# A change to a kernel

A Trainium2 kernel in raw Bass. Each change is traced through the code before it is run; then its result is given, and at the end why.

## The inputs

From the reference program:

~~~python
kernel_name = 'mk_xattn_ffn_d1_seqx_r4_d366f7'
~~~

The reference program's inputs, by name, type and shape:

~~~text
x: float32 [2, 1024, 256]
ctx_1024: float32 [2, 77, 256]
L0_xattn_ln_m_g: float32 [256]
L0_xattn_ln_m_b: float32 [256]
L0_xattn_ln_l_g: float32 [256]
L0_xattn_ln_l_b: float32 [256]
L0_xattn_Wq: float32 [256, 1024]
L0_xattn_Wkv: float32 [256, 2048]
L0_xattn_Wout: float32 [1024, 256]
L0_ffn_group_centroids: float32 [8, 256]
L0_ffn_expert_centroids: float32 [32, 256]
L0_ffn_bias: float32 [32]
L0_ffn_wg: float32 [32, 256, 512]
L0_ffn_wu: float32 [32, 256, 512]
L0_ffn_wd: float32 [32, 512, 256]
L0_ffn_sg: float32 [256, 512]
L0_ffn_su: float32 [256, 512]
L0_ffn_sd: float32 [512, 256]
~~~

## The kernel

This version passes the check below. Parts that the changes do not touch are left out, as marked.

~~~python
from contextlib import ExitStack
import concourse.bass as bass
from concourse import mybir
F32 = mybir.dt.float32
F32R = mybir.dt.float32r
I32 = mybir.dt.int32
U32 = mybir.dt.uint32
ALU = mybir.AluOpType
ACT = mybir.ActivationFunctionType
AX = mybir.AxisListType
P = 128
class Chain:
    def __init__(self, eng, sem):
        self.eng, self.sem, self.n = eng, sem, 0
    def done(self, ins):
        self.n += 1
        ins.then_inc(self.sem, 1)
    def wait(self):
        self.eng.wait_ge(self.sem, self.n)
QUADS = 4
KEY_TILES = 9
PROJECT = [("k", 0), ("k", 1), ("q", 0), ("q", 1), ("k", 2)]
def attention_plan():
    def projections(b, before=None):
        events = []
        for n, (kind, i) in enumerate(PROJECT):
            events.append((kind, b, i))
            if before is not None:
                events += [("av", before, part) for part in ((0, 1), (2, 3), (4, 5), (6,), (7, 8))[n]]
        q0 = b * QUADS
        events += [("v", b, 0), ("max", q0, 0), ("v", b, 1), ("max", q0, 1)]
        if before is not None:
            events.append(("norm", before))
        events += [("v", b, 2), ("max", q0, 2), ("max", q0, 3)]
        if before == 2 * QUADS - 1:
            events += [("out", before, 0), ("out", before, 1)]
        return events
    loop = []
    for b in range(2):
        q0 = b * QUADS
        if b:
            loop += [(ev, 0) for ev in projections(b, q0 - 1)]
        loop.append((("row", q0), 0))
        for q in range(q0, q0 + QUADS):
            for kt in range(KEY_TILES):
                loop.append((("st", q, kt), 0))
                if q > q0:
                    loop.append((("av", q - 1, kt), 0))
                if q + 1 < q0 + QUADS:
                    if kt in (0, 1, 3, 5):
                        loop.append((("max", q + 1, (0, 1, 3, 5).index(kt)), 0))
                    if kt == 7:
                        loop.append((("row", q + 1), 0))
                if kt == 0 and q >= q0 + 2:
                    loop.append((("norm", q - 2), 0))
                if q == q0 + 3 and kt in (4, 6):
                    loop.append((("out", q - 2, kt // 2 - 2), 0))
                if q == q0 and b and kt in (4, 6):
                    loop.append((("out", q - 1, kt // 2 - 2), 0))
                if q == 7 and kt == 6:
                    loop.append((("w", 0), 1))
        loop.append((("norm", q0 + 2), 0))
    last = 2 * QUADS - 1
    loop += [(ev, 0 if ev[1] == last else 1) for ev in projections(0, last)]
    before = [("w", 0)] + projections(0)
    ring = [ev for ev in before if ev[0] in ("k", "q", "v")] + [("out", last, 0), ("out", last, 1)]
    ring += [ev for ev, ahead in loop if ev[0] in ("k", "q", "v", "row", "out") and ev not in ring]
    return [(ev, 0) for ev in before], loop, ring
def xattn_moe(nc, x, ctx_in, ln_m_g, ln_m_b, ln_l_g, ln_l_b, Wq, Wkv, Wout, group_c, expert_c, e_bias,
              wg, wu, wd, sg, su, sd, out):
    B, S, D = x.shape
    CT = ctx_in.shape[1]
    INNER = Wq.shape[1]
    DH = 64
    H = INNER // DH
    HP = H // 2
    DT = D // P
    QT_N = S // P
    NT = B * QT_N
    NTOK = B * S
    KEYS = S + CT
    KT_N = QT_N + 1
    G, E = group_c.shape[0], expert_c.shape[0]
    TOPG, TOPK = G // 2, 4
    PER_G = E // G
    HID = wg.shape[2]
    HT = HID // P
    CAP = max(1, int(NTOK / E * TOPK * 1.25))
    CTL = -(-CAP // P)
    CROWS = -(-CAP // CTL)
    CAP_TILES = [(c, min(CROWS, CAP - c)) for c in range(0, CAP, CROWS)]
    SLOTS = E * CAP
    ROWS = NTOK + CAP
    EPS = 1e-5
    GE = G + E
    JOBS_A = B * DT * 2 + DT
    BEFORE, LOOP, RING = attention_plan()
    LAST = [item for item in LOOP if item[1] == 0]
    JOBS_HP = len(RING)
    J_CEN = JOBS_A + 8
    J_HT = JOBS_A + HP * JOBS_HP + 2
    assert DT == 2 and KT_N == KEY_TILES
    J_SHARED = J_HT + NT // 4 * DT
    J_EXPERT = J_SHARED + NT
    assert JOBS_A % 2 == JOBS_HP % 2 == J_SHARED % 2 == J_EXPERT % 2 == 0
    NCHUNK = NTOK // 512
    HI_HP = 10
    WPIECES = 4
    tbl = nc.dram_tensor("slot_table", [SLOTS + NTOK * TOPK, 2], I32, kind="Internal").ap()
    hrows = nc.dram_tensor("h_rows", [ROWS, D], F32, kind="Internal").ap()
    acc = nc.dram_tensor("acc_rows", [ROWS, D], F32, kind="Internal").ap()
    with ExitStack() as stack:
        def sb(name, shape, dt=F32):
            return stack.enter_context(nc.sbuf_tensor(name, shape, dt))
        def sem(name):
            return stack.enter_context(nc.semaphore(name))
# ... lines 117 to 122 left out
        W = DT * HID
        R_KV, R_REST = 2 * DT * B * KEYS, 6 * W + 2 * HT * 512
        arena_r = sb("arena_r", [P, R_KV + R_REST], F32R)
        arena = sb("arena", [P, max(6 * W + 4 * CTL * D + 4 * D + 4 * 512, 2 * KT_N * (512 + P) + DT * 3 * P + 2 * 512)])
        def carver(mem, start=0):
            at = [start]
            def carve(words, pattern=None, **dims):
                at[0] += words
                part = mem[:, at[0] - words:at[0]]
                return part.rearrange(pattern, **dims) if pattern else part
            return carve
# ... lines 134 to 149 left out
        hid_hi, hid_lo = (carve(HT * 512, "p (k n) -> p k n", k=HT) for _ in range(2))
# ... lines 151 to 156 left out
        def gate_up(w, i):
            return w[:, i * W:(i + 1) * W].rearrange("p (k n) -> p k n", k=DT)
        def down_of(w):
            return w[:, 2 * W:3 * W].rearrange("p (k n) -> p k n", k=HT)
# ... lines 161 to 167 left out
        ident = sb("ident", [P, P])
# ... lines 169 to 175 left out
        cen = sb("cen", [GE, D])
        cstat = sb("cstat", [GE, 4])
        cT = sb("cT", [P, DT, GE])
# ... lines 179 to 193 left out
        before = sb("before", [P, NT, E])
# ... lines 195 to 197 left out
        slot = sb("slot", [P, NT, TOPK], I32)
# ... lines 199 to 201 left out
        ROWK = [slice(0, DH), slice(DH, P)]
        OTHER = [slice(DH, P), slice(0, DH)]
        MROW = [slice(DH, DH + 4), slice(0, 4)]
# ... lines 205 to 207 left out
        ps_m = stack.enter_context(nc.psum_tensor("ps_m", [P, 3, 512], F32))
        ps_st = stack.enter_context(nc.psum_tensor("ps_st", [P, 2, 512], F32))
        ps_o = stack.enter_context(nc.psum_tensor("ps_o", [P, 512], F32))
        ps_t = [stack.enter_context(nc.psum_tensor(f"ps_t{i}", [P, 512], F32)) for i in range(2)]
        scores_m = ps_m[:, :, :].rearrange("p a n -> p (a n)")
        ey_bank = (ps_o, ps_m[:, 2, :])
# ... lines 214 to 226 left out
        z_ready = sem("z_ready")
        job_ready = [sem(f"job_ready{i}") for i in range(2)]
        job_free = [sem(f"job_free{i}") for i in range(2)]
# ... lines 230 to 261 left out
        hid_done = sem("hid_done")
# ... lines 263 to 271 left out
        ey_ready = sem("ey_ready")
        ysb_ready = sem("ysb_ready")
        ysb_free = sem("ysb_free")
        add_out = sem("add_out")
        final_out = sem("final_out")
        def job_of(ev, last=False):
            j = JOBS_A + RING.index(ev)
            if ev[:2] == ("out", 2 * QUADS - 1):
                j += JOBS_HP - (8 if last else 0)
            return j
        def bank_free(eng, j, more=0):
            eng.wait_ge(job_free[j % 2], j // 2 + 1 + more)
        def job_done(eng, j, more=0):
            eng.wait_ge(job_free[j % 2], j // 2 + 2 + more)
        def job_filled(eng, j, more=0):
            eng.wait_ge(job_ready[j % 2], j // 2 + 1 + more)
        block = stack.enter_context(nc.Block())
# ... lines 289 to 306 left out
            def load_pair(hp):
                for i, (w, col) in enumerate(((Wq, 0), (Wkv, 0), (Wkv, INNER))):
                    sp.dma_start(w_hp[:, :, i, :],
                                 w[:, bass.ds(hp * P + col, P)].rearrange("(k p) n -> p k n", p=P))\
                      .then_inc(w_in, 16)
# ... lines 312 to 315 left out
            def load_weights(slot, gate, up, down):
                for i, w in enumerate((gate, up, down)):
                    sp.dma_start(w_raw[slot][:, i * W:(i + 1) * W].rearrange("p (k n) -> p k n", n=w.shape[-1]),
                                 w).then_inc(ew_in[slot], 16)
            def of_expert(w, e):
                return w[bass.ds(e, 1)].rearrange("o (k p) n -> p (o k) n", p=P)
# ... lines 322 to 336 left out
            def load_ids(dst, e, done):
                sp.dma_start(dst[0:CROWS, 0:CTL - 1, :],
                             tbl[bass.ds(e * CAP, (CTL - 1) * CROWS), :].rearrange("(c p) w -> p c w", p=CROWS))\
                  .then_inc(done, 16)
                lo, rows = CAP_TILES[-1]
                sp.dma_start(dst[0:rows, CTL - 1, :], tbl[bass.ds(e * CAP + lo, rows), :]).then_inc(done, 16)
            def feed(par, turn, weights):
                e = turn * 2 + par
                sp.wait_ge(job_ready[1], (J_EXPERT // 2 - 2 + 1) + e)
                load_ids(ids_g[:, par], e, idg_in[par])
                if weights:
                    sp.wait_ge(w_lo_done, e * WPIECES)
                    load_weights((par + 1) % 2, *(of_expert(w, e) for w in (wg, wu, wd)))
                sp.wait_ge(ysb_free, e + 1)
                load_ids(ids_s[:, par], e, ids_in[par])
# ... lines 352 to 360 left out
        def _(pool):
# ... lines 362 to 393 left out
                seq.wait()
            pool.sem_inc(pair_consts, 1)
            pool.sem_inc(ysb_free, 2)
            def attend(events, pair):
                for ev, ahead in events:
                    hp = pair + ahead
                    if ev[0] == "k" and ev[2] == 2:
                        b = ev[1]
                        pool.wait_ge(pair_hi, hp * HI_HP + (b + 1) * 5)
                        pool.sem_inc(pool_step, 1)
                        for h in range(2):
                            pool.dma_start(k2[h][ROWK[h], 0:KEYS], k1[h][ROWK[h], 0:KEYS])\
                                .then_inc(copies_in[b], 16)
                            pool.dma_start(q1[h][OTHER[h], :], q1[h][ROWK[h], :]).then_inc(copies_in[b], 16)
                    if ev[0] == "norm":
                        own = ROWK[ev[1] % 2]
                        pool.wait_ge(rinv_ready, hp * 8 + ev[1] + 1)
                        pool.tensor_tensor(oT[own, :], oT[own, :], rinv[own, :], ALU.mult).then_inc(o_normed, 1)
            attend(BEFORE, 0)
            with pool.Fori(0, HP - 1) as hp:
                attend(LOOP, hp)
            attend(LAST, HP - 1)
            pool.wait_ge(init_out, 48)
            pool.wait_ge(slots_ready, 1)
            for t in range(NT):
# ... lines 419 to 422 left out
            def gather(par, turn):
                pool.wait_ge(hrows_out, 16 * (NT // 4))
                pool.wait_ge(idg_in[par], turn * 32 + 32)
                pool.sem_inc(pool_step, 1)
                for c, (_, rows) in enumerate(CAP_TILES):
                    pool.indirect_dma_start(
                        out=xg[par][0:rows, c, :], out_offset=None, in_=hrows[:, :],
                        in_offset=bass.IndirectOffsetOnAxis(ap=ids_g[0:rows, par, c, 0:1].bitcast(U32), axis=0))\
                        .then_inc(rows_in[par], 16)
# ... lines 432 to 454 left out
        def _(pe):
# ... lines 456 to 478 left out
            def product(ps, pairs):
                for n, (a, m) in enumerate(pairs):
                    mm = pe.matmul(ps, a, m, start=(n == 0), stop=(n == len(pairs) - 1))
                return mm
            def split_pairs(a_hi, a_lo, m_hi, m_lo):
                return [(a_hi, m_hi), (a_hi, m_lo), (a_lo, m_hi)]
            pe.wait_ge(kv_split, B * DT)
            pe.wait_ge(pair_consts, 1)
            pe.wait_ge(ones_ready, 1)
            pe.wait_ge(wout_in, 16)
            def attend(events, pair, last=False):
                for ev, ahead in events:
                    kind, a = ev[0], ev[1]
                    hp = pair + ahead
                    more = hp * (JOBS_HP // 2)
                    if ev in RING:
                        jn = job_of(ev, last)
                        bank = ps_t[jn % 2]
                        bank_free(pe, jn, more)
                    if kind in "kq":
# ... lines 499 to 546 left out
                    if kind == "av":
                        kt = ev[2]
                        if kt == 0:
                            pe.wait_ge(o_free, hp * 8 + a + 1)
                            job_done(pe, job_of(("v", a // QUADS, 1)), more)
                            job_done(pe, job_of(("v", a // QUADS, 2)), more)
                        pe.wait_ge(exp_done, hp * 72 + a * KT_N + kt + 1 + 2)
                        rows = P if kt < QT_N else CT
                        mm = pe.matmul(ps_o[:, :], vals[0:rows, kt, a % 2, :], probsT[0:rows, a % 2, kt, :],
                                       start=(kt == 0), stop=(kt == KT_N - 1))
                        if kt == KT_N - 1:
                            mm.then_inc(o_ready, 1)
                    if kind == "out":
                        pe.wait_ge(o_normed, hp * 8 + a + 1)
                        for i in range(2):
                            c = (ev[2] * 2 + i) * P
                            mm = pe.matmul(bank[:, i * D:(i + 1) * D], oT[:, c:c + P],
                                           wout_sb[:, bass.ds(hp, 1), :].rearrange("p o n -> p (o n)"),
                                           start=True, stop=True)
                        mm.then_inc(job_ready[jn % 2], 1)
            pe.wait_ge(w_in, 48)
            attend(BEFORE, 0)
            pe.wait_ge(z_ready, B + 2)
            for k in range(DT):
                j = J_CEN + k
                bank_free(pe, j)
                pe.transpose(ps_t[j % 2][:, 0:GE], cen[:, k * P:(k + 1) * P], ident[0:GE, 0:GE])\
                  .then_inc(job_ready[j % 2], 1)
            with pe.Fori(0, HP - 1) as hp:
                attend(LOOP, hp)
            attend(LAST, HP - 1, last=True)
            j = J_HT
            def turn_h(g):
                nonlocal j
                pe.wait_ge(h_ready, g + 1)
                for k in range(DT):
                    bank_free(pe, j)
                    for i in range(4):
                        mm = pe.transpose(ps_t[j % 2][:, i * P:(i + 1) * P],
                                          h_sb[:, g * 4 + i, k * P:(k + 1) * P], ident[:, :])
                    mm.then_inc(job_ready[j % 2], 1)
                    j += 1
# ... lines 589 to 604 left out
            def up(slot, width, x_hi, x_lo, g0):
                for ht in range(HT):
                    pe.wait_ge(gu_free, g0 + ht + 1)
                    c = slice(ht * P, (ht + 1) * P)
                    for i, bank in enumerate((ps_m, ps_st)):
                        w_h, w_l = gate_up(ws_hi[slot], i), gate_up(ws_lo[slot], i)
                        mm = product(bank[:, ht % 2, 0:width],
                                     [p for k in range(DT)
                                      for p in split_pairs(w_h[:, k, c], w_l[:, k, c], x_hi(k), x_lo(k))])
                    mm.then_inc(gu_ready, 1)
            def down_pairs(slot, lo, rows):
                d_h, d_l = down_of(ws_hi[slot]), down_of(ws_lo[slot])
                return [p for k in range(HT)
                        for p in split_pairs(hid_hi[:, k, lo:lo + rows], hid_lo[:, k, lo:lo + rows],
                                             d_h[:, k, :], d_l[:, k, :])]
            pe.wait_ge(w_lo_done, WPIECES)
            with pe.Fori(0, NCHUNK) as c:
                up(0, 512, lambda k: hT_hi[:, k, bass.ds(c * 512, 512)],
                   lambda k: hT_lo[:, k, bass.ds(c * 512, 512)], c * HT)
                for i in range(4):
                    jj = J_SHARED + i
                    bank_free(pe, jj, c * 2)
                    if i == 0:
                        pe.wait_ge(hid_done, c * HT + HT + 2)
                    product(ps_t[jj % 2][:, 0:D], down_pairs(0, i * P, P)).then_inc(job_ready[jj % 2], 1)
            def turn_rows(par, turn):
                pe.wait_ge(rows_in[par], turn * (16 * CTL) + 16 * CTL)
                for k in range(DT):
                    jj = J_EXPERT + par * DT + k
                    bank_free(pe, jj, turn * DT)
                    for c, (lo, rows) in enumerate(CAP_TILES):
                        mm = pe.transpose(ps_t[jj % 2][:, lo:lo + rows], xg[par][0:rows, c, k * P:(k + 1) * P],
                                          ident[0:rows, 0:rows])
                    mm.then_inc(job_ready[jj % 2], 1)
            def expert_up(par, turn):
                e = turn * 2 + par
                pe.wait_ge(w_lo_done, e * WPIECES + 2 * WPIECES)
                for k in range(DT):
                    job_done(pe, J_EXPERT + par * DT + k, turn * DT)
                up((par + 1) % 2, CAP, lambda k: xe_hi[:, k, :], lambda k: xe_lo[:, k, :],
                   NCHUNK * HT + turn * (2 * HT) + par * HT)
            def expert_down(par, turn):
                y0 = turn * (2 * CTL) + par * CTL
                pe.wait_ge(hid_done, NCHUNK * HT + turn * (2 * HT) + par * HT + HT + 2)
                for c, (lo, rows) in enumerate(CAP_TILES):
                    pe.wait_ge(ysb_ready, y0 + c + 1)
                    product(ey_bank[(par * CTL + c) % 2][0:rows, 0:D], down_pairs((par + 1) % 2, lo, rows))\
                        .then_inc(ey_ready, 1)
            turn_rows(0, 0)
            with pe.Fori(0, E // 2 - 1) as i:
                expert_up(0, i)
# ... lines 656 to 667 left out
        def _(dve):
# ... lines 669 to 677 left out
            def spread(src, sts, lo, n, rows=P):
                for t in range(n):
                    seq.done(dve.bn_stats(sts[0:rows, t, :], src[0:rows, t, :]))
                seq.wait()
                for t in range(n):
                    ins = dve.bn_aggr(mv[0:rows, lo + t, :], sts[0:rows, t, :])
                    seq.done(ins)
                seq.wait()
            def normed(dst, src, lo, n, rows=P):
                seq.done(dve.reciprocal(rstd[0:rows, lo:lo + n], std[0:rows, lo:lo + n]))
                seq.wait()
                for t in range(n):
                    seq.done(dve.tensor_scalar(dst[0:rows, t, :], src[0:rows, t, :], mv[0:rows, lo + t, 0:1],
                                               rstd[0:rows, lo + t:lo + t + 1], ALU.subtract, ALU.mult))
                seq.wait()
# ... lines 693 to 745 left out
            seq.done(dve.memset(vals[:, :, :, :], 1.0))
            seq.wait()
            dve.sem_inc(ones_ready, 1)
            def attend(events, pair, last=False):
                for ev, ahead in events:
                    kind, a = ev[0], ev[1]
                    hp = pair + ahead
                    more = hp * (JOBS_HP // 2)
                    if ev in RING:
                        jn = job_of(ev, last)
                        bank, free = ps_t[jn % 2], job_free[jn % 2]
                    if kind == "w":
                        dve.wait_ge(w_hi_ready, hp + 1)
                        dve.tensor_tensor(w_lo[:, :, :, :], w_hp[:, :, 0:2, :], w_hi[:, :, :, :].bitcast(F32),
                                          ALU.subtract).then_inc(w_split, 1)
                    if kind in "kq":
                        lo, w = ((0, 512), (512, 512), (S, CT))[ev[2]]
                        dve.wait_ge(pair_hi, hp * HI_HP + a * 5 + PROJECT.index((kind, ev[2])) + 1)
                        for h in range(2):
                            if kind == "k":
                                ins = dve.tensor_tensor(k1[h][OTHER[h], lo:lo + w], bank[ROWK[h], 0:w],
                                                        k1[h][ROWK[h], lo:lo + w].bitcast(F32), ALU.subtract)
                            else:
                                ins = dve.scalar_tensor_tensor(q2[h][ROWK[h], lo:lo + w], bank[ROWK[h], 0:w],
                                                               DH ** -0.5, q1[h][ROWK[h], lo:lo + w].bitcast(F32),
                                                               ALU.mult, ALU.subtract)
                        ins.then_inc(free, 1)
                    if kind == "max":
                        dve.wait_ge(max_ready, hp * 32 + a * 4 + ev[2] + 1)
                        c = MROW[a % 2].start + ev[2]
                        dve.tensor_reduce(neg[a % 2][:, c:c + 1], scores_m[:, 0:KEYS], AX.X, ALU.max, negate=True)\
                           .then_inc(max_done, 1)
                    if kind == "row":
                        r = MROW[a % 2]
                        c = a % QUADS // 2 * 512
                        job_filled(dve, jn, more)
                        dve.tensor_tensor(q2[a % 2][r, c:c + 512], bank[r, :],
                                          mask4[r, :, :].rearrange("p a n -> p (a n)"), ALU.mult).then_inc(free, 1)
                    if kind == "norm":
                        own = ROWK[a % 2]
                        dve.wait_ge(o_free, hp * 8 + a + 2)
                        dve.reciprocal(rinv[own, :], rinv[own, :]).then_inc(rinv_ready, 1)
                    if kind == "out":
                        t = a // QUADS * QT_N + a % QUADS // 2 * 4 + ev[2] * 2
                        job_filled(dve, jn, more)
                        dve.tensor_tensor(x_sb[:, t:t + 2, :], x_sb[:, t:t + 2, :],
                                          bank[:, :].rearrange("p (t n) -> p t n", t=2), ALU.add).then_inc(free, 1)
            attend(BEFORE, 0)
            for k in range(DT):
                jj = J_CEN + k
                job_filled(dve, jj)
                dve.tensor_copy(cT[:, k, :], ps_t[jj % 2][:, 0:GE]).then_inc(job_free[jj % 2], 1)
            with dve.Fori(0, HP - 1) as hp:
                attend(LOOP, hp)
            attend(LAST, HP - 1, last=True)
            def weights_lo(slot, idx, piece):
                c = slice(piece * 3 * W // WPIECES, (piece + 1) * 3 * W // WPIECES)
                dve.wait_ge(w_hi_done, idx + 1)
                dve.tensor_tensor(ws_lo[slot][:, c], w_raw[slot][:, c], ws_hi[slot][:, c].bitcast(F32),
                                  ALU.subtract).then_inc(w_lo_done, 1)
# ... lines 806 to 839 left out
            def top4(src, width):
                for t in range(NT):
                    seq.done(dve.max(top8[:, t, :], src[:, t, 0:width]))
                seq.wait()
                for t in range(NT):
                    seq.done(dve.max_index(top8i[:, t, :], top8[:, t, :], src[:, t, 0:width]))
                seq.wait()
                seq.done(dve.tensor_copy(topf[:, :, :], top8i[:, :, 0:TOPK]))
                seq.wait()
            def hot(dst, width):
                seq.done(dve.tensor_tensor(dst, topf[:, :, :].unsqueeze(3).broadcast_to([P, NT, TOPK, width]),
                                           iota_e[:, 0:width].unsqueeze(1).unsqueeze(1)
                                           .broadcast_to([P, NT, TOPK, width]), ALU.is_equal))
                seq.wait()
# ... lines 854 to 910 left out
            def hidden(g0, width, between=None):
                def low(ht):
                    dve.wait_ge(hid_hi_done, g0 + ht + 1)
                    dve.tensor_tensor(hid_lo[:, ht, 0:width], hid32[ht % 2][:, 0:width],
                                      hid_hi[:, ht, 0:width].bitcast(F32), ALU.subtract).then_inc(hid_done, 1)
                for ht in range(HT):
                    dve.wait_ge(hid_done, g0 + ht + 1)
                    dve.wait_ge(silu_done, g0 + ht + 1)
                    dve.tensor_tensor(hid32[ht % 2][:, 0:width], silu[ht % 2][:, 0:width],
                                      ps_st[:, ht % 2, 0:width], ALU.mult).then_inc(gu_free, 1)
                    if ht:
                        low(ht - 1)
                    if between:
                        between(ht)
                low(HT - 1)
# ... lines 926 to 936 left out
            def rows_lo(par, turn):
                for k in range(DT):
                    jn = J_EXPERT + par * DT + k
                    dve.wait_ge(xe_hi_done, turn * (2 * DT) + par * DT + k + 1)
                    dve.tensor_tensor(xe_lo[:, k, :], ps_t[jn % 2][:, 0:CAP], xe_hi[:, k, :].bitcast(F32),
                                      ALU.subtract).then_inc(job_free[jn % 2], 1)
            def expert(par, turn, more=True):
                n = turn * (2 * WPIECES) + (par + 2) * WPIECES
                hidden(NCHUNK * HT + turn * (2 * HT) + par * HT, CAP,
                       (lambda ht: weights_lo(par, n + ht, ht)) if more else None)
                if more:
                    rows_lo((par + 1) % 2, turn + par)
            for piece in range(WPIECES):
                weights_lo(1, WPIECES + piece, piece)
            rows_lo(0, 0)
            with dve.Fori(0, E // 2 - 1) as i:
# ... lines 953 to 957 left out
        def _(act):
            act.sem_inc(ysb_ready, 2)
            act.wait_ge(consts, 2)
            def root(n, lo, cnt, rows=P):
                act.wait_ge(var_ready, n)
                act.activation(std[0:rows, lo:lo + cnt], mv[0:rows, lo:lo + cnt, 1], ACT.Sqrt, bias=eps[0:rows, :])\
                   .then_inc(std_ready, 1)
# ... lines 965 to 977 left out
                    act.activation(kvT_hi[:, k, c], kvT[:, k, c], ACT.Copy).then_inc(kv_hi, 1)
            act.preload_act_table(ACT.Exp)
            act.sem_inc(exp_done, 2)
            def attend(events, pair, last=False):
                for ev, ahead in events:
                    kind, a = ev[0], ev[1]
                    hp = pair + ahead
                    if kind == "w":
                        act.wait_ge(w_in, hp * 48 + 48)
                        act.activation(w_hi[:, :, :, :], w_hp[:, :, 0:2, :], ACT.Copy).then_inc(w_hi_ready, 1)
                    if kind in "kq":
                        jn = job_of(ev, last)
                        lo, w = ((0, 512), (512, 512), (S, CT))[ev[2]]
                        job_filled(act, jn, hp * (JOBS_HP // 2))
                        for h in range(2):
                            ins = act.activation((k1 if kind == "k" else q1)[h][ROWK[h], lo:lo + w],
                                                 ps_t[jn % 2][ROWK[h], 0:w],
                                                 ACT.Copy, scale=1.0 if kind == "k" else DH ** -0.5)
                        ins.then_inc(pair_hi, 1)
                    if kind == "v":
                        t, n = ((0, 4), (4, 4), (8, 1))[ev[2]]
                        rows = P if t < QT_N else CT
                        jn = job_of(ev, last)
                        job_filled(act, jn, hp * (JOBS_HP // 2))
                        for h in range(2):
                            ins = act.activation(vals[0:rows, t:t + n, h, ROWK[h]],
                                                 ps_t[jn % 2][0:rows, 0:n * P]
                                                 .rearrange("p (t h d) -> p h t d", t=n, h=2)[:, h], ACT.Copy)
                        ins.then_inc(job_free[jn % 2], 1)
                    if kind == "av" and ev[2] == KT_N - 1:
                        own, sums = ROWK[a % 2], OTHER[a % 2]
                        act.wait_ge(o_ready, hp * 8 + a + 1)
                        act.activation(oT[own, :], ps_o[own, :], ACT.Copy)
                        act.activation(rinv[own, :], ps_o[sums, :], ACT.Copy).then_inc(o_free, 1)
                    if kind == "out" and ev[2] == 1:
                        job_filled(act, job_of(ev, last), hp * (JOBS_HP // 2))
                    if kind == "st":
                        n = a * KT_N + ev[2]
                        rows = P if ev[2] < QT_N else CT
                        act.wait_ge(st_ready, hp * 72 + n + 1)
                        act.activation(probsT[0:rows, a % 2, ev[2], :], ps_st[0:rows, n % 2, :], ACT.Exp)\
                           .then_inc(exp_done, 1)
            attend(BEFORE, 0)
            with act.Fori(0, HP - 1) as hp:
                attend(LOOP, hp)
            attend(LAST, HP - 1, last=True)
            jj = J_HT
            for g in range(NT // 4):
                root(roots + g + 1, g * 4, 4)
# ... lines 1027 to 1037 left out
            def weights_hi(slot, piece):
                c = slice(piece * 3 * W // WPIECES, (piece + 1) * 3 * W // WPIECES)
                act.activation(ws_hi[slot][:, c], w_raw[slot][:, c], ACT.Copy).then_inc(w_hi_done, 1)
# ... lines 1041 to 1047 left out
            def activate(g0, width, between=None):
                def high(ht):
                    act.wait_ge(gu_free, g0 + ht + 2 + 1)
                    act.activation(hid_hi[:, ht, 0:width], hid32[ht % 2][:, 0:width], ACT.Copy)\
                       .then_inc(hid_hi_done, 1)
                for ht in range(HT):
                    act.wait_ge(gu_ready, g0 + ht + 1)
                    act.activation(silu[ht % 2][:, 0:width], ps_m[:, ht % 2, 0:width], ACT.Silu)\
                       .then_inc(silu_done, 1)
                    if ht:
                        high(ht - 1)
                    if between:
                        between(ht)
                high(HT - 1)
            with act.Fori(0, NCHUNK) as c:
                activate(c * HT, 512)
            def rows_hi(par, turn):
                for k in range(DT):
                    jn = J_EXPERT + par * DT + k
                    job_filled(act, jn, turn * DT)
                    act.activation(xe_hi[:, k, :], ps_t[jn % 2][:, 0:CAP], ACT.Copy).then_inc(xe_hi_done, 1)
            def expert(par, turn, more=True):
                if more:
                    act.wait_ge(ew_in[par], turn * 48 + (96 if par == 0 else 96))
                activate(NCHUNK * HT + turn * (2 * HT) + par * HT, CAP,
                         (lambda ht: weights_hi(par, ht)) if more else None)
                if more:
                    rows_hi((par + 1) % 2, turn + par)
                y0 = turn * (2 * CTL) + par * CTL
                act.wait_ge(ids_in[par], turn * 32 + 32)
                for c, (_, rows) in enumerate(CAP_TILES):
                    act.wait_ge(ey_ready, y0 + c + 1)
                    act.activation(y_sb[par][0:rows, c, :], ey_bank[(par * CTL + c) % 2][0:rows, 0:D], ACT.Copy,
                                   scale=ids_s[0:rows, par, c, 1:2].bitcast(F32)).then_inc(ysb_ready, 1)
# ... lines 1082 to 1092 left out
_INS = ['x', 'ctx_1024', 'L0_xattn_ln_m_g', 'L0_xattn_ln_m_b', 'L0_xattn_ln_l_g', 'L0_xattn_ln_l_b', 'L0_xattn_Wq',
        'L0_xattn_Wkv', 'L0_xattn_Wout', 'L0_ffn_group_centroids', 'L0_ffn_expert_centroids', 'L0_ffn_bias',
        'L0_ffn_wg', 'L0_ffn_wu', 'L0_ffn_wd', 'L0_ffn_sg', 'L0_ffn_su', 'L0_ffn_sd']
def kernel(**inputs):
# ... lines 1097 to 1102 left out
    for name in _INS:
        a = _np.ascontiguousarray(inputs[name])
        arrays[f"in_{name}_dram"] = a
        args.append(nc.dram_tensor(f"in_{name}_dram", a.shape, _mybir.dt.from_np(a.dtype), kind="ExternalInput").ap())
    out = nc.dram_tensor("out_0_dram", inputs['x'].shape, F32, kind="ExternalOutput").ap()
# ... lines 1108 to 1111 left out
~~~

## The check

Each version is built for the chip and then run in the instruction-level simulator with its race detector on. The run must end, and the outputs must be finite and agree with the reference within bounds. A version can fail by a data race, a semaphore race, a deadlock, NaN or inf, wrong values, a read of memory that it has not written, or a refusal by the build. The simulator fills memory that was never written with NaN and refuses most reads of bytes that still belong to an earlier tile.

## Change 1, to the kernel above

~~~diff
--- before.py
+++ after.py
@@ -21,51 +21,44 @@
 KEY_TILES = 9
 PROJECT = [("k", 0), ("k", 1), ("q", 0), ("q", 1), ("k", 2)]
 def attention_plan():
-    def projections(b, before=None):
-        events = []
+    last = 2 * QUADS - 1
+    def batch(b, before):
+        def old(*ev):
+            return ev, int(b == 0)
+        avs = [old("av", before, part) for part in range(KEY_TILES)]
+        events = avs[0:2]
         for n, (kind, i) in enumerate(PROJECT):
-            events.append((kind, b, i))
-            if before is not None:
-                events += [("av", before, part) for part in ((0, 1), (2, 3), (4, 5), (6,), (7, 8))[n]]
+            events += [((kind, b, i), 0)] + avs[2 + n * 2:4 + n * 2]
         q0 = b * QUADS
-        events += [("v", b, 0), ("max", q0, 0), ("v", b, 1), ("max", q0, 1)]
-        if before is not None:
-            events.append(("norm", before))
-        events += [("v", b, 2), ("max", q0, 2), ("max", q0, 3)]
-        if before == 2 * QUADS - 1:
-            events += [("out", before, 0), ("out", before, 1)]
-        return events
-    loop = []
-    for b in range(2):
-        q0 = b * QUADS
-        if b:
-            loop += [(ev, 0) for ev in projections(b, q0 - 1)]
-        loop.append((("row", q0), 0))
+        for i in range(3):
+            events += [(("v", b, i), 0), (("max", q0, i), 0)]
+        events += [(("max", q0, 3), 0), (("row", q0), 0)]
         for q in range(q0, q0 + QUADS):
             for kt in range(KEY_TILES):
-                loop.append((("st", q, kt), 0))
+                events.append((("st", q, kt), 0))
                 if q > q0:
-                    loop.append((("av", q - 1, kt), 0))
+                    events.append((("av", q - 1, kt), 0))
                 if q + 1 < q0 + QUADS:
                     if kt in (0, 1, 3, 5):
-                        loop.append((("max", q + 1, (0, 1, 3, 5).index(kt)), 0))
+                        events.append((("max", q + 1, (0, 1, 3, 5).index(kt)), 0))
                     if kt == 7:
-                        loop.append((("row", q + 1), 0))
-                if kt == 0 and q >= q0 + 2:
-                    loop.append((("norm", q - 2), 0))
+                        events.append((("row", q + 1), 0))
+                if (q, kt) == (q0, 2):
+                    events.append(old("norm", before - 1))
+                if (q, kt) == (q0 + 1, 0):
+                    events.append(old("norm", before))
+                if q == q0 + 1 and kt in (4, 6):
+                    events.append(old("out", before, kt // 2 - 2))
+                if q >= q0 + 2 and kt == 0:
+                    events.append((("norm", q - 2), 0))
                 if q == q0 + 3 and kt in (4, 6):
-                    loop.append((("out", q - 2, kt // 2 - 2), 0))
-                if q == q0 and b and kt in (4, 6):
-                    loop.append((("out", q - 1, kt // 2 - 2), 0))
-                if q == 7 and kt == 6:
-                    loop.append((("w", 0), 1))
-        loop.append((("norm", q0 + 2), 0))
-    last = 2 * QUADS - 1
-    loop += [(ev, 0 if ev[1] == last else 1) for ev in projections(0, last)]
-    before = [("w", 0)] + projections(0)
-    ring = [ev for ev in before if ev[0] in ("k", "q", "v")] + [("out", last, 0), ("out", last, 1)]
-    ring += [ev for ev, ahead in loop if ev[0] in ("k", "q", "v", "row", "out") and ev not in ring]
-    return [(ev, 0) for ev in before], loop, ring
+                    events.append((("out", q - 2, kt // 2 - 2), 0))
+        return events
+    pair = [(("w", 0), 0)] + batch(0, last) + batch(1, QUADS - 1)
+    first = [(("cen", ev[2]) if back else ev, 0) for ev, back in pair if not back or ev[0] == "out"]
+    end = [(("av", last, part), 0) for part in range(KEY_TILES)]
+    end += [(("norm", last - 1), 0), (("norm", last), 0), (("out", last, 0), 0), (("out", last, 1), 0)]
+    return first, pair, end, [ev for ev, back in pair if ev[0] in ("k", "q", "v", "row", "out")]
 def xattn_moe(nc, x, ctx_in, ln_m_g, ln_m_b, ln_l_g, ln_l_b, Wq, Wkv, Wout, group_c, expert_c, e_bias,
               wg, wu, wd, sg, su, sd, out):
     B, S, D = x.shape
@@ -94,10 +87,8 @@
     EPS = 1e-5
     GE = G + E
     JOBS_A = B * DT * 2 + DT
-    BEFORE, LOOP, RING = attention_plan()
-    LAST = [item for item in LOOP if item[1] == 0]
+    FIRST, PAIR, END, RING = attention_plan()
     JOBS_HP = len(RING)
-    J_CEN = JOBS_A + 8
     J_HT = JOBS_A + HP * JOBS_HP + 2
     assert DT == 2 and KT_N == KEY_TILES
     J_SHARED = J_HT + NT // 4 * DT
@@ -274,11 +265,10 @@
         ysb_free = sem("ysb_free")
         add_out = sem("add_out")
         final_out = sem("final_out")
-        def job_of(ev, last=False):
-            j = JOBS_A + RING.index(ev)
-            if ev[:2] == ("out", 2 * QUADS - 1):
-                j += JOBS_HP - (8 if last else 0)
-            return j
+        def job_of(ev, end=False):
+            if ev[0] == "cen":
+                ev = ("out", 2 * QUADS - 1, ev[1])
+            return JOBS_A + (ev[2] if end else RING.index(ev))
         def bank_free(eng, j, more=0):
             eng.wait_ge(job_free[j % 2], j // 2 + 1 + more)
         def job_done(eng, j, more=0):
@@ -394,9 +384,9 @@
                 seq.wait()
             pool.sem_inc(pair_consts, 1)
             pool.sem_inc(ysb_free, 2)
-            def attend(events, pair):
-                for ev, ahead in events:
-                    hp = pair + ahead
+            def attend(events, pair, end=False):
+                for ev, back in events:
+                    hp = pair - back
                     if ev[0] == "k" and ev[2] == 2:
                         b = ev[1]
                         pool.wait_ge(pair_hi, hp * HI_HP + (b + 1) * 5)
@@ -409,10 +399,10 @@
                         own = ROWK[ev[1] % 2]
                         pool.wait_ge(rinv_ready, hp * 8 + ev[1] + 1)
                         pool.tensor_tensor(oT[own, :], oT[own, :], rinv[own, :], ALU.mult).then_inc(o_normed, 1)
-            attend(BEFORE, 0)
-            with pool.Fori(0, HP - 1) as hp:
-                attend(LOOP, hp)
-            attend(LAST, HP - 1)
+            attend(FIRST, 0)
+            with pool.Fori(1, HP) as hp:
+                attend(PAIR, hp)
+            attend(END, HP - 1, end=True)
             pool.wait_ge(init_out, 48)
             pool.wait_ge(slots_ready, 1)
             for t in range(NT):
@@ -486,13 +476,13 @@
             pe.wait_ge(pair_consts, 1)
             pe.wait_ge(ones_ready, 1)
             pe.wait_ge(wout_in, 16)
-            def attend(events, pair, last=False):
-                for ev, ahead in events:
+            def attend(events, pair, end=False):
+                for ev, back in events:
                     kind, a = ev[0], ev[1]
-                    hp = pair + ahead
-                    more = hp * (JOBS_HP // 2)
-                    if ev in RING:
-                        jn = job_of(ev, last)
+                    hp = pair - back
+                    more = (pair + end) * (JOBS_HP // 2)
+                    if kind == "cen" or ev in RING:
+                        jn = job_of(ev, end)
                         bank = ps_t[jn % 2]
                         bank_free(pe, jn, more)
                     if kind in "kq":
@@ -548,14 +538,18 @@
                         kt = ev[2]
                         if kt == 0:
                             pe.wait_ge(o_free, hp * 8 + a + 1)
-                            job_done(pe, job_of(("v", a // QUADS, 1)), more)
-                            job_done(pe, job_of(("v", a // QUADS, 2)), more)
+                            job_done(pe, job_of(("v", a // QUADS, 1)), hp * (JOBS_HP // 2))
+                            job_done(pe, job_of(("v", a // QUADS, 2)), hp * (JOBS_HP // 2))
                         pe.wait_ge(exp_done, hp * 72 + a * KT_N + kt + 1 + 2)
                         rows = P if kt < QT_N else CT
                         mm = pe.matmul(ps_o[:, :], vals[0:rows, kt, a % 2, :], probsT[0:rows, a % 2, kt, :],
                                        start=(kt == 0), stop=(kt == KT_N - 1))
                         if kt == KT_N - 1:
                             mm.then_inc(o_ready, 1)
+                    if kind == "cen":
+                        pe.wait_ge(z_ready, B + 2)
+                        pe.transpose(bank[:, 0:GE], cen[:, a * P:(a + 1) * P], ident[0:GE, 0:GE])\
+                          .then_inc(job_ready[jn % 2], 1)
                     if kind == "out":
                         pe.wait_ge(o_normed, hp * 8 + a + 1)
                         for i in range(2):
@@ -565,16 +559,10 @@
                                            start=True, stop=True)
                         mm.then_inc(job_ready[jn % 2], 1)
             pe.wait_ge(w_in, 48)
-            attend(BEFORE, 0)
-            pe.wait_ge(z_ready, B + 2)
-            for k in range(DT):
-                j = J_CEN + k
-                bank_free(pe, j)
-                pe.transpose(ps_t[j % 2][:, 0:GE], cen[:, k * P:(k + 1) * P], ident[0:GE, 0:GE])\
-                  .then_inc(job_ready[j % 2], 1)
-            with pe.Fori(0, HP - 1) as hp:
-                attend(LOOP, hp)
-            attend(LAST, HP - 1, last=True)
+            attend(FIRST, 0)
+            with pe.Fori(1, HP) as hp:
+                attend(PAIR, hp)
+            attend(END, HP - 1, end=True)
             j = J_HT
             def turn_h(g):
                 nonlocal j
@@ -612,21 +600,28 @@
                                      [p for k in range(DT)
                                       for p in split_pairs(w_h[:, k, c], w_l[:, k, c], x_hi(k), x_lo(k))])
                     mm.then_inc(gu_ready, 1)
-            def down_pairs(slot, lo, rows):
+            def down(slot, tiles, banks, g0, claim, done):
                 d_h, d_l = down_of(ws_hi[slot]), down_of(ws_lo[slot])
-                return [p for k in range(HT)
-                        for p in split_pairs(hid_hi[:, k, lo:lo + rows], hid_lo[:, k, lo:lo + rows],
-                                             d_h[:, k, :], d_l[:, k, :])]
+                begun = (0, 1)
+                order = [(k, c) for c in begun for k in range(HT - 1)] + [(HT - 1, c) for c in begun]
+                order += [(k, c) for c in range(2, len(tiles)) for k in range(HT)]
+                for k, c in order:
+                    lo, rows = tiles[c]
+                    if k == 0:
+                        claim(c)
+                    if c == 0:
+                        pe.wait_ge(hid_done, g0 + k + 1 + 2)
+                    for n, (a, m) in enumerate(split_pairs(hid_hi[:, k, lo:lo + rows], hid_lo[:, k, lo:lo + rows],
+                                                           d_h[:, k, :], d_l[:, k, :])):
+                        mm = pe.matmul(banks[c], a, m, start=(k == 0 and n == 0), stop=(k == HT - 1 and n == 2))
+                    if k == HT - 1:
+                        mm.then_inc(done[c], 1)
             pe.wait_ge(w_lo_done, WPIECES)
             with pe.Fori(0, NCHUNK) as c:
                 up(0, 512, lambda k: hT_hi[:, k, bass.ds(c * 512, 512)],
                    lambda k: hT_lo[:, k, bass.ds(c * 512, 512)], c * HT)
-                for i in range(4):
-                    jj = J_SHARED + i
-                    bank_free(pe, jj, c * 2)
-                    if i == 0:
-                        pe.wait_ge(hid_done, c * HT + HT + 2)
-                    product(ps_t[jj % 2][:, 0:D], down_pairs(0, i * P, P)).then_inc(job_ready[jj % 2], 1)
+                down(0, [(i * P, P) for i in range(4)], [ps_t[i % 2][:, 0:D] for i in range(4)], c * HT,
+                     lambda i: bank_free(pe, J_SHARED + i, c * 2), [job_ready[i % 2] for i in range(4)])
             def turn_rows(par, turn):
                 pe.wait_ge(rows_in[par], turn * (16 * CTL) + 16 * CTL)
                 for k in range(DT):
@@ -645,11 +640,10 @@
                    NCHUNK * HT + turn * (2 * HT) + par * HT)
             def expert_down(par, turn):
                 y0 = turn * (2 * CTL) + par * CTL
-                pe.wait_ge(hid_done, NCHUNK * HT + turn * (2 * HT) + par * HT + HT + 2)
-                for c, (lo, rows) in enumerate(CAP_TILES):
-                    pe.wait_ge(ysb_ready, y0 + c + 1)
-                    product(ey_bank[(par * CTL + c) % 2][0:rows, 0:D], down_pairs((par + 1) % 2, lo, rows))\
-                        .then_inc(ey_ready, 1)
+                down((par + 1) % 2, CAP_TILES,
+                     [ey_bank[(par * CTL + c) % 2][0:rows, 0:D] for c, (_, rows) in enumerate(CAP_TILES)],
+                     NCHUNK * HT + turn * (2 * HT) + par * HT,
+                     lambda c: pe.wait_ge(ysb_ready, y0 + c + 1), [ey_ready] * CTL)
             turn_rows(0, 0)
             with pe.Fori(0, E // 2 - 1) as i:
                 expert_up(0, i)
@@ -746,13 +740,13 @@
             seq.done(dve.memset(vals[:, :, :, :], 1.0))
             seq.wait()
             dve.sem_inc(ones_ready, 1)
-            def attend(events, pair, last=False):
-                for ev, ahead in events:
+            def attend(events, pair, end=False):
+                for ev, back in events:
                     kind, a = ev[0], ev[1]
-                    hp = pair + ahead
-                    more = hp * (JOBS_HP // 2)
-                    if ev in RING:
-                        jn = job_of(ev, last)
+                    hp = pair - back
+                    more = (pair + end) * (JOBS_HP // 2)
+                    if kind == "cen" or ev in RING:
+                        jn = job_of(ev, end)
                         bank, free = ps_t[jn % 2], job_free[jn % 2]
                     if kind == "w":
                         dve.wait_ge(w_hi_ready, hp + 1)
@@ -785,19 +779,18 @@
                         own = ROWK[a % 2]
                         dve.wait_ge(o_free, hp * 8 + a + 2)
                         dve.reciprocal(rinv[own, :], rinv[own, :]).then_inc(rinv_ready, 1)
+                    if kind == "cen":
+                        job_filled(dve, jn, more)
+                        dve.tensor_copy(cT[:, a, :], bank[:, 0:GE]).then_inc(free, 1)
                     if kind == "out":
                         t = a // QUADS * QT_N + a % QUADS // 2 * 4 + ev[2] * 2
                         job_filled(dve, jn, more)
                         dve.tensor_tensor(x_sb[:, t:t + 2, :], x_sb[:, t:t + 2, :],
                                           bank[:, :].rearrange("p (t n) -> p t n", t=2), ALU.add).then_inc(free, 1)
-            attend(BEFORE, 0)
-            for k in range(DT):
-                jj = J_CEN + k
-                job_filled(dve, jj)
-                dve.tensor_copy(cT[:, k, :], ps_t[jj % 2][:, 0:GE]).then_inc(job_free[jj % 2], 1)
-            with dve.Fori(0, HP - 1) as hp:
-                attend(LOOP, hp)
-            attend(LAST, HP - 1, last=True)
+            attend(FIRST, 0)
+            with dve.Fori(1, HP) as hp:
+                attend(PAIR, hp)
+            attend(END, HP - 1, end=True)
             def weights_lo(slot, idx, piece):
                 c = slice(piece * 3 * W // WPIECES, (piece + 1) * 3 * W // WPIECES)
                 dve.wait_ge(w_hi_done, idx + 1)
@@ -943,9 +936,11 @@
             def expert(par, turn, more=True):
                 n = turn * (2 * WPIECES) + (par + 2) * WPIECES
                 hidden(NCHUNK * HT + turn * (2 * HT) + par * HT, CAP,
-                       (lambda ht: weights_lo(par, n + ht, ht)) if more else None)
+                       (lambda ht: ht < 2 and weights_lo(par, n + ht, ht)) if more else None)
                 if more:
                     rows_lo((par + 1) % 2, turn + par)
+                    for piece in range(2, WPIECES):
+                        weights_lo(par, n + piece, piece)
             for piece in range(WPIECES):
                 weights_lo(1, WPIECES + piece, piece)
             rows_lo(0, 0)
@@ -978,17 +973,18 @@
                     act.activation(kvT_hi[:, k, c], kvT[:, k, c], ACT.Copy).then_inc(kv_hi, 1)
             act.preload_act_table(ACT.Exp)
             act.sem_inc(exp_done, 2)
-            def attend(events, pair, last=False):
-                for ev, ahead in events:
+            def attend(events, pair, end=False):
+                for ev, back in events:
                     kind, a = ev[0], ev[1]
-                    hp = pair + ahead
+                    hp = pair - back
+                    more = (pair + end) * (JOBS_HP // 2)
                     if kind == "w":
                         act.wait_ge(w_in, hp * 48 + 48)
                         act.activation(w_hi[:, :, :, :], w_hp[:, :, 0:2, :], ACT.Copy).then_inc(w_hi_ready, 1)
                     if kind in "kq":
-                        jn = job_of(ev, last)
+                        jn = job_of(ev, end)
                         lo, w = ((0, 512), (512, 512), (S, CT))[ev[2]]
-                        job_filled(act, jn, hp * (JOBS_HP // 2))
+                        job_filled(act, jn, more)
                         for h in range(2):
                             ins = act.activation((k1 if kind == "k" else q1)[h][ROWK[h], lo:lo + w],
                                                  ps_t[jn % 2][ROWK[h], 0:w],
@@ -997,8 +993,8 @@
                     if kind == "v":
                         t, n = ((0, 4), (4, 4), (8, 1))[ev[2]]
                         rows = P if t < QT_N else CT
-                        jn = job_of(ev, last)
-                        job_filled(act, jn, hp * (JOBS_HP // 2))
+                        jn = job_of(ev, end)
+                        job_filled(act, jn, more)
                         for h in range(2):
                             ins = act.activation(vals[0:rows, t:t + n, h, ROWK[h]],
                                                  ps_t[jn % 2][0:rows, 0:n * P]
@@ -1010,17 +1006,17 @@
                         act.activation(oT[own, :], ps_o[own, :], ACT.Copy)
                         act.activation(rinv[own, :], ps_o[sums, :], ACT.Copy).then_inc(o_free, 1)
                     if kind == "out" and ev[2] == 1:
-                        job_filled(act, job_of(ev, last), hp * (JOBS_HP // 2))
+                        job_filled(act, job_of(ev, end), more)
                     if kind == "st":
                         n = a * KT_N + ev[2]
                         rows = P if ev[2] < QT_N else CT
                         act.wait_ge(st_ready, hp * 72 + n + 1)
                         act.activation(probsT[0:rows, a % 2, ev[2], :], ps_st[0:rows, n % 2, :], ACT.Exp)\
                            .then_inc(exp_done, 1)
-            attend(BEFORE, 0)
-            with act.Fori(0, HP - 1) as hp:
-                attend(LOOP, hp)
-            attend(LAST, HP - 1, last=True)
+            attend(FIRST, 0)
+            with act.Fori(1, HP) as hp:
+                attend(PAIR, hp)
+            attend(END, HP - 1, end=True)
             jj = J_HT
             for g in range(NT // 4):
                 root(roots + g + 1, g * 4, 4)
@@ -1070,9 +1066,11 @@
                 if more:
                     act.wait_ge(ew_in[par], turn * 48 + (96 if par == 0 else 96))
                 activate(NCHUNK * HT + turn * (2 * HT) + par * HT, CAP,
-                         (lambda ht: weights_hi(par, ht)) if more else None)
+                         (lambda ht: ht < 2 and weights_hi(par, ht)) if more else None)
                 if more:
                     rows_hi((par + 1) % 2, turn + par)
+                    for piece in range(2, WPIECES):
+                        weights_hi(par, piece)
                 y0 = turn * (2 * CTL) + par * CTL
                 act.wait_ge(ids_in[par], turn * 32 + 32)
                 for c, (_, rows) in enumerate(CAP_TILES):
~~~

### Trace

1. The diff in order.
 - attention_plan becomes `batch` with a `back` flag, giving FIRST, PAIR, END and RING.
 - J_CEN is removed, and job_of gains `end` and a "cen" kind.
 - Pool attend and loops change to FIRST, `Fori(1, HP)`, END.
 - PE attend: `more = (pair + end) * 16`, av's job_done uses hp, and the centroid transposes become events.
 - PE `down` replaces `down_pairs`. It interleaves tiles 0 and 1 and waits hid_done per k, for ps_t, ps_o and ps_m bank 2.
 - DVE attend gets the cen copy into cT. DVE expert moves weights_lo pieces 2 and 3 after rows_lo.
 - ACT attend gets `more`. ACT expert moves weights_hi pieces 2 and 3 after rows_hi.

2. Ring length. Per batch there are 5 k/q, 3 v, 4 rows and 4 outs, so 32 in all and JOBS_HP // 2 = 16. JOBS_A is 2*2*2+2 = 10. Order in batch 0: k,k,q,q,k at 0-4, v at 5-7, row0 8, row1 9, out(7) 10-11, row2 12, row3 13, out(1) 14-15. Batch 1 begins at 16, as it did in the old ring, so v(1,2) is still index 23.

3. Does job numbering stay gapless? In FIRST, cen 0 and 1 map to out(7) positions 10 and 11. In pair 1, out(7) of pair 0 uses `more` = 16, giving job 10+10+32, the slot of pair 1. In END, `job_of` gives JOBS_A + 0 and 1, with more = HP*16: jobs 10+32*HP and the next. J_HT is 10+32*HP+2. Every job has one PE fill and one free (DVE for k/q/row/out/cen, ACT for v), so the counts match.

4. Is every old event met once? Slices `avs[0:2]` then [2:4],[4:6],[6:8],[8:10] and an empty one cover 9 parts. FIRST drops the av(7) and norm(6), norm(7) of a previous pair. Pair 1 then supplies them with hp = 0, and END supplies the last with hp = HP-1. o_ready order is av 0..6, then 7. o_normed order is norm 0,1 then 2 at (4,2), 3 at (5,0), 4, 5, then 6 at (0,2) of the next pair and 7 at (1,0). The thresholds `hp * 8 + a + 1` fit that order, with `a * KT_N + kt` offsets in exp_done likewise.

5. Can oT be overwritten before out(7) has read it? ACT writes oT in av(0,8), at q=1, kt=8. ACT's `job_filled(act, job_of(ev, end), more)` for out(7,1) stands at q=1, kt=6, so the matmuls have ended, and those followed `pe.wait_ge(o_normed, hp * 8 + a + 1)` with a=7. For av(7,8), row half 1 of oT and rinv was last used by norm(5) and out(5), whose ACT wait is at q=7, kt=6. In batch 1, av(4,8) at q=5, kt=8 follows out(3,1) at kt=6, and av(3,8) follows out(1). Pool's read of rinv is covered by the same o_normed chain.

6. Does the moved av still see its vals and probsT? All av(7) parts precede the first v of the next batch on PE. ACT writes vals only after that v job is filled, and matmuls complete in program order per the Trainium skill's TensorE page. job_done for v uses hp = pair-1, thus the old pair's count; in END hp = HP-1 is right too. probsT[1] is rewritten by exp of st(1,kt), which waits st_ready, issued after av(7). ps_o is claimed by o_free.

7. Does "w" at pair start hang or race? ACT waits w_in hp*48+48, as before. ACT has already passed v(1,2) of the previous pair, so the k/q matmuls that read w_hi have ended. DVE's w_lo follows w_hi_ready. The SP load gate is in left-out lines; the ring index of the v jobs is unmoved. ACT held at w leaves PE free to run av(7,0..), whose exps were issued in the earlier trip. PE then needs ACT for k's hi part, and ACT's next waits, k0 filled and o_ready, follow the common list order. No cycle appears.

8. DVE order around new outs: norm(7) at (1,0), out(7,0) kt 4, max kt 5, out(7,1) kt 6, row2 kt 7. PE's row2 (job 12) needs job 10 freed, which DVE does before row2. Max waits use unchanged counts. DVE norm needs o_free of av(7,8), executed by ACT before k2 of that batch.

9. cen: z_ready >= B+2 must not depend on a later DVE action. The old DVE copied cT directly after attend(BEFORE), with nothing between, so that increment did not come from DVE code after BEFORE. Tuples ("cen", n) have length 2; `ev[2]` is read only behind kind tests, and "cen" is not a substring of "kq". Every engine keeps its sequence; ACT and Pool ignore cen. `pair + end` adds a Python bool to a loop value; bool is an int, and no printed line refuses it.

10. `down`, shared chunk c. WPIECES matched to `between(ht)` means HT = 4. Order: (0..2, tile 0), (0..2, tile 1), (3,0), (3,1), then tiles 2 and 3. Tile 0 waits hid_done c*4+k+3; the initial value is 2, so low(k) is complete, and DVE had waited hid_hi_done, which covers hid_hi. Tile 1 reads k already waited for. Tiles 0 and 1 lie in ps_t[0] and ps_t[1], two banks, so a `start` does not clear the other's bits under the skill's zero-region rule. Tile 2 claims after tile 0 has stopped, on its job_free. J_SHARED is even by the assert, so parity agrees. Claim of tile 1 now precedes the last hid waits; it needs tile 3 of the previous chunk freed. Its consumer is in left-out lines and is not guessed at.

11. Expert down. claim(1) needs ysb_ready y0+2, i.e. y0 real copies: all those of the previous expert. ACT issues these before the next `activate`, so moving the claim ahead of hid_done makes no cycle. claim(2) needs tile 0 copied, as before. CTL of 1 would make index 1 fail, but load_ids' `0:CTL - 1` transfer would then be empty in the passing version. Consecutive c alternate ps_o and ps_m bank 2; ACT's silu reads ps_m banks 0 and 1, DVE reads ps_st, so PE's earlier start shares no bank. ey_ready rises in the order 0, 1, 2.

12. hid_hi for the next chunk: ACT `high` waits gu_free, behind silu and gu_ready of an `up` that PE issues after `down`. The overwrite stays ordered.

13. Weight pieces: ACT does 0, 1 in activate, rows_hi, then 2, 3, then the y copies. DVE does 0, 1, rows_lo, then 2, 3, waiting w_hi_done n+piece+1 in increasing order. rows_lo waits xe_hi_done, which ACT issues before pieces 2 and 3. `expert_up` still waits the full e*4+8. ACT reached rows_hi before the y copies earlier too, so PE's turn order is not newly constrained.

14. Weighing: numbering, overwrite guards and wait orders all hold on the printed lines. The riskiest new access is ACT's av(0,8) write of oT after the deferred out(7), closed by the out(7,1) job_filled wait. What remains is tile 1's earlier claim and the SP gate in unseen lines. A pass is the forecast.

Verdict before the run: it passes the check (chance of passing: 86 in 100).

### Result

The version passed the check.

## Why change 1 passed

A near version deadlocked:

~~~text
DeadlockException: Deadlock detected!
simulate(): machine quiescent with 11 timeline(s) still parked — deadlock:
  Core 0: ACT waits for PE, PE waits for DVE, DVE waits for ACT.
  The program has branches, so an instruction said to be still to come may never run.
  Core 0: ACT is stuck at I-4633 (Activation, kernel.py:989): job_ready0 (Sem114) is 21 and must be >= 22. PE I-1479 (Matmult, kernel.py:471) would add 1, but comes 12 instructions after I-1457, where PE is stuck; 26 more instructions would add to it.
[cut]
~~~

From that version to this one:

~~~diff
--- before.py
+++ after.py
@@ -539,6 +539,6 @@
                         if kt == 0:
                             pe.wait_ge(o_free, hp * 8 + a + 1)
-                            job_done(pe, job_of(("v", a // QUADS, 1)), more)
-                            job_done(pe, job_of(("v", a // QUADS, 2)), more)
+                            job_done(pe, job_of(("v", a // QUADS, 1)), hp * (JOBS_HP // 2))
+                            job_done(pe, job_of(("v", a // QUADS, 2)), hp * (JOBS_HP // 2))
                         pe.wait_ge(exp_done, hp * 72 + a * KT_N + kt + 1 + 2)
                         rows = P if kt < QT_N else CT
~~~

The easiest break is the deferred `av(7)`. `batch` puts its first parts at the head of a pair, yet they read `vals` of the pair before. `more` now counts by `pair`, so the two `job_done` calls need their own count, `hp * (JOBS_HP // 2)`.

In the first PAIR trip, hp is 0. `v(1,1)` and `v(1,2)` are jobs 32 and 33, so the thresholds are 16 + 2 = 18 on each `job_free`, long met. With `more` = 16 they become 34. JOBS_A plus FIRST is 42 jobs, 21 per parity, so with a start value of 1 (taken from the wait formulas; its increment is not printed) `job_free` stands at 22 at most. The missing increments need matmuls that PE issues only after this wait.

The near version's message fits. ACT's wait for 22 with `job_ready0` at 21 is `k(0,0)` of pair 1: 10 // 2 + 1 + 16 = 22. PE is parked 12 instructions before that fill, likely at this `job_done`. DVE likely waits on `pair_hi` from ACT.

The rule is the code's: an engine must not wait on a job that it fills itself later. The deferred `out(7)` is also safe: ACT's `job_filled` on `out(7,1)` precedes its next write of `oT`.

On a chip. No chip run of this version is shown, and a pass in the simulator leaves that open.

The trace in hindsight. Step 6 decided it: "job_done for v uses hp = pair-1, thus the old pair's count", and hp = HP-1 in END. Recounted, that gives 18 in the first trip. The step names the line but not the hang it prevents; step 14 ranked the `oT` overwrite as riskier.

One slip: step 8 calls row2 "job 12" and its predecessor "job 10". Those are ring positions; with JOBS_A the jobs are 22 and 20, plus 32 per pair, and the step's conclusion stands. The ring positions, 42 jobs before the loop, index 23, `e*4+8` and the `ysb_ready` claims all recount.

Step 9's `z_ready` source, step 7's SP gate and step 10's consumer and initial `hid_done` value rested on left-out lines. The pass settles these for the simulator, along with the `pair + end` sum.

To carry over. When software pipelining moves work of one trip into the next, recompute for each wait which trip's count it needs. Check that the deferred item does not wait on jobs that its own engine fills later.
